# A change to a kernel

A Trainium2 kernel in raw Bass. Each change is traced through the code before it is run; then its result is given, and at the end why.

## The inputs

From the reference program:

~~~python
kernel_name = 'mk_gnn_resnorm_d2_gnn_r8_fd6dff'
_drawn_inputs = setup_inputs
def setup_inputs(seed: int=0):
    np.random.seed(seed)
    _w = jnp.asarray
    def _rec_inputs():
        import jax
        import jax.numpy as jnp
        _gk = jax.random.key(seed)
        x = -0.0009044 + 1 * jax.random.normal(jax.random.fold_in(_gk, 1), (12500, 16), jnp.float32)
        src = jax.random.randint(jax.random.fold_in(_gk, 2), (400000,), 0, 12500, jnp.int32)
        dst = jax.random.randint(jax.random.fold_in(_gk, 3), (400000,), 0, 12500, jnp.int32)
        _o = jnp.argsort(dst, stable=True)
        src = src[_o]
        dst = dst[_o]
        edge_attr_16 = 0.000189758 + 1.00013 * jax.random.normal(jax.random.fold_in(_gk, 11), (400000, 16), jnp.float32)
        edge_attr_2 = jax.random.uniform(jax.random.fold_in(_gk, 12), (400000, 2), jnp.float32, 0.0, 1)
        return (x, src, dst, edge_attr_16, edge_attr_2)
    x, src, dst, edge_attr_16, edge_attr_2 = _rec_inputs()
    def _L0_gnn_setup():
        import jax, jax.numpy as jnp
        import numpy as np
        N_NODES = 12500
        N_EDGES = 400000
        N_CH = 16
        DT_MIN, DT_MAX = (0.01, 2.0)
        EPS = 1e-06
        key = jax.random.key(seed)
        k1, k2, k3 = jax.random.split(key, 3)
        u = jax.random.normal(k1, (N_NODES, N_CH), dtype=jnp.float32)
        edge_index = jax.random.randint(k2, (2, N_EDGES), 0, N_NODES, dtype=jnp.int64)
        edge_attr = jax.random.uniform(k3, (N_EDGES, 2), dtype=jnp.float32)
        dt = jnp.full((1,), 0.2, dtype=jnp.float32)
        g = jnp.full((1,), 9.81, dtype=jnp.float32)
        return {'u': u, 'edge_index': edge_index, 'edge_attr': edge_attr, 'dt': dt, 'g': g}
    _L0_gnn_all = _L0_gnn_setup()
    _L0_gnn_in = {k: v for k, v in _L0_gnn_all.items() if k in ('dt', 'g')}
    del _L0_gnn_all
    def _L1_gnn_setup():
        import jax, jax.numpy as jnp
        import numpy as np
        N_NODES = 12500
        N_EDGES = 400000
        D_FEAT = 16
        key = jax.random.key(seed)
        k1, k2, k3 = jax.random.split(key, 3)
        x = jax.random.normal(k1, (N_NODES, D_FEAT), dtype=jnp.float32)
        edge_index = jax.random.randint(k2, (2, N_EDGES), 0, N_NODES, dtype=jnp.int64)
        edge_attr = jax.random.normal(k3, (N_EDGES, D_FEAT), dtype=jnp.float32)
        return {'x': x, 'edge_index': edge_index, 'edge_attr': edge_attr}
    _L1_gnn_all = _L1_gnn_setup()
    _L1_gnn_in = {k: v for k, v in _L1_gnn_all.items() if k in ()}
    del _L1_gnn_all
    return {'x': x, 'src': src, 'dst': dst, 'edge_attr_16': edge_attr_16, 'edge_attr_2': edge_attr_2, 'L0_gnn_dt': _L0_gnn_in['dt'], 'L0_gnn_g': _L0_gnn_in['g']}
def setup_inputs(seed=0):
    import zlib
    import numpy as np
    out = dict(_drawn_inputs(seed))
    spreads = {}
    factors = {}
    for name, (base, spread) in spreads.items():
        noise = np.random.default_rng([zlib.crc32(name.encode()), seed]).standard_normal(out[name].shape)
        drawn = base * np.exp(spread * noise) if base else spread * noise
        out[name] = jnp.asarray(drawn.astype(out[name].dtype))
    for name, factor in factors.items():
        out[name] = (out[name] * factor).astype(out[name].dtype)
    return out
~~~

## The kernel

This version passes the check below. Parts that the changes do not touch are left out, as marked.

~~~python
import concourse.bass as bass
from concourse import mybir
from contextlib import ExitStack
def gnn_kernel(nc, x, src, dst, edge_attr_16, edge_attr_2, dt_in, g_in, out):
    f32, bf16, f16, i32 = mybir.dt.float32, mybir.dt.bfloat16, mybir.dt.float16, mybir.dt.int32
    ALU = mybir.AluOpType
    ACT = mybir.ActivationFunctionType
    AX = mybir.AxisListType.X
    ds = bass.ds
    P = 128
    NODES, F = x.shape
    EDGES = src.shape[0]
    J = 25
    CH = P * J
    C = EDGES // CH
    assert C * CH == EDGES and C % 2 == 1 and C <= P and C >= 7
    LO = P // F
    HI = -(-NODES // LO)
    HB = -(-HI // 4)
    HCOL = 4 * HB
    WIN = 112
    SPL = 3
    HLV = 2
    V = 2 * F + 2
    ONE = V - 1
    PADN = NODES + 140
    XR = 125
    XC = NODES // XR
    HT = -(-HI // P)
    FULLH = NODES // LO // P
    RING = 10
    assert NODES <= 1 << 14 and WIN == 16 * 7
    EPS = 1e-5
    xparts_d = nc.dram_tensor("xparts_d", [PADN, SPL * F], bf16, kind="Internal").ap()
    rel_d = nc.dram_tensor("rel_d", [C, CH], f16, kind="Internal").ap()
# ... lines 36 to 40 left out
    with ctx:
        def sb(name, shape, dt):
            return ctx.enter_context(nc.sbuf_tensor(name, shape, dt))
        def pb(name, shape, dt):
            return ctx.enter_context(nc.psum_tensor(name, shape, dt))
        def sem(name):
            return ctx.enter_context(nc.semaphore(name))
# ... lines 48 to 55 left out
        node_of_dst = sb("node_of_dst", [P, 2, J, P], bf16)
        more_node = sb("more_node", [P, J, WIN], bf16)
        more_rel = sb("more_rel", [P, J], f32)
        dst_of_node = sb("dst_of_node", [P, 2, J, WIN], bf16)
        dst_rel = sb("dst_rel", [P, 2, J], f32)
        dst_rel2 = sb("dst_rel2", [P, J, 2], f16)
        lo_i = sb("lo_i", [P, J], i32)
        hi_i = sb("hi_i", [P, J], i32)
        hi_f = sb("hi_f", [P, 2, J], f32)
        lo_hot = sb("lo_hot", [P, J, LO], f16)
        lo_rows = sb("lo_rows", [P, J, LO, F], f16)
        dx = sb("dx", [P, J], f32)
        w = sb("w", [P, J], f32)
        x_dst = sb("x_dst", [P, J, F], f32)
        x_dst_more = sb("x_dst_more", [P, J, F], f32)
        left = sb("left", [P, J, ONE], f32)
        pay = sb("pay", [P, J, F + 1], f32)
        parts = sb("parts", [P, J, SPL, V], bf16)
        halves = sb("halves", [P, J, HLV, F], f16)
        spread = sb("spread", [P, 2, J, HLV, LO, F], f16)
        top = sb("top", [P, J], f32)
        scale = sb("scale", [P, 2, J], f32)
        unscale = sb("unscale", [P, J], f32)
        scaled = sb("scaled", [P, J, F], f32)
        hi_hot = sb("hi_hot", [P, RING, HCOL], bf16)
        dst_sum = sb("dst_sum", [P, PADN], f32)
# ... lines 82 to 87 left out
        ident = sb("ident", [P, P], f32)
        ident_b = sb("ident_b", [P, P], bf16)
        x_fin = sb("x_fin", [P, HT, P], f32)
        before = sb("before", [P, P], f32)
        ones = sb("ones", [P, P], f32)
        zeros = sb("zeros", [P, P], bf16)
        lim = sb("lim", [P, 4], f32)
# ... lines 95 to 100 left out
        gdt = sb("gdt", [P, 4], f32)
        ps_src = pb("ps_src", [P, 4, 512], f32)
        ps_x = pb("ps_x", [P, 3, 512], f32)
        ps_w = pb("ps_w", [P, 512], f32)
        PER = 10
        TPB = 512 * 4 // (P * 2)
# ... lines 107 to 111 left out
        CLEAR = (2 * XC * F, 2 * XC * F + CH)
# ... lines 113 to 128 left out
        dve_step = sem("dve_step")
# ... lines 130 to 161 left out
        win_added = sem("win_added")
        hi_hot_ready = sem("hi_hot_ready")
        hi_hot_free = sem("hi_hot_free")
# ... lines 165 to 170 left out
        more_b = sem("more_b")
        more_dhot = sem("more_dhot")
        more_sum = sem("more_sum")
        x_fin_clear = sem("x_fin_clear")
        x_fin_loaded = sem("x_fin_loaded")
        src_done = sem("src_done")
        src_in = sem("src_in")
        fin_dst = sem("fin_dst")
        fin_count = sem("fin_count")
        attr_ready = sem("attr_ready")
        fin_ps = sem("fin_ps")
        fin_free = sem("fin_free")
        var_ready = sem("var_ready")
        std_ready = sem("std_ready")
        out_ready = sem("out_ready")
        out_done = sem("out_done")
        block = ctx.enter_context(nc.Block())
        PAIRS = (C - 3) // 2
        def bc(ap, axis, n):
            u = ap.unsqueeze(axis)
            shape = list(u.shape)
            shape[axis] = n
            return u.to_broadcast(shape)
        def later(base, g, first):
            return nc.s_assert_within(base + (g - first + 1) * WIN, 0, NODES - 1,
                                      skip_runtime_bounds_check_because="windows are counted up to the one that holds the greatest dst")
        def further_span(eng, c):
            return nc.values_load_multi_w_load_instructions(more_tab[0:1, ds(c, 2)], engines=[eng.engine], min_val=0, max_val=C * (NODES // WIN))[1]
        def further_in(eng, span, body):
            first, last = span
            with eng.If(last > first):
                with eng.Fori(first, last) as g:
                    body(g, first)
        HALF = LO // 2
        ps_fin = ps_src[:, :, :].rearrange("p q n -> p (q n)")[:, 0:HT * P]
        def fin_bank(h, half):
            return [ps_x[:, 0, :], ps_x[:, 1, :], ps_x[:, 2, :], ps_w][h % 2 * 2 + half]
        big = spread[:, :, :, :, :, :].rearrange("p b j k l f -> p (b j k l f)").bitcast(f32)
        NF = HT * P
        sum_f = big[:, 0:HT * LO * V].rearrange("p (h l v) -> p h l v", h=HT, l=LO)
        rest_v = hi_hot[:, :, :].rearrange("p r c -> p (r c)").bitcast(f32)
        src_t = rest_v[:, 0:HCOL]
        u_all = rest_v[:, HCOL:HCOL + NF].rearrange("p (h m) -> p h m", h=HT)
        tmp_all = rest_v[:, HCOL + NF:HCOL + 2 * NF].rearrange("p (h m) -> p h m", h=HT)
        attr = rest_v[:, HCOL + 2 * NF:HCOL + 3 * NF].rearrange("p (h m) -> p h m", h=HT)
        stat = rest_v[:, HCOL + 3 * NF:]
        TAIL = NODES * F - FULLH * P * P
        TROW, TCOL = TAIL // P, TAIL % P
        SUM_AT, ROWS_AT = 11, 4
        PIECES = {0: ["x_of_dst"], 1: ["dst_rel", "dst_hot"], 2: ["dst_hot"], 3: ["dst_hot"], 4: ["dst_hot"], 5: ["dst_hot", "diff"],
                  6: ["pay"], 7: ["scale"], 8: ["scaled"], 9: ["left"], 10: ["parts"],
                  12: ["spread"], 13: ["spread"], 14: ["spread"], 15: ["spread"], 16: ["spread"], 17: ["spread"], 18: ["spread"],
                  19: ["spread"], 20: ["spread"], 21: ["spread"], 22: ["slope"], 23: ["window", "attr_left"], 24: ["attr_parts"]}
        FIRST_HALF = ["dst_rel", "dst_hot", "slope", "attr_left", "attr_parts"]
        FIVES = J // 5
        A_STEPS, B_STEPS = 3 + FIVES, 14 + HLV * FIVES
        NSTEP = A_STEPS + B_STEPS
        HOTS_FREE, HOTS_READY = 5, 2
        def slot(c, j):
            return (c % 2 * J + j) % RING
        @block.sync
        def _(sp):
            def load_src(c, b):
                sp.dma_start(src_i[:, b, :], src_v[ds(c, 1), :, :].rearrange("o p j -> (o p) j")).then_inc(src_loaded[b], 16)
            def load_dst(c, b):
                sp.dma_start(dst_i[:, b, :], dst_v[ds(c, 1), :, :].rearrange("o p j -> (o p) j")).then_inc(dst_loaded[b], 16)
            def load_a2(c, b):
                sp.dma_start(a2[:, b, :], a2_v[ds(c, 1), :, :].rearrange("o p j -> (o p) j")).then_inc(a2_loaded[b], 16)
            def load_a16(c, b):
                sp.dma_start(a16[:, b, :], a16_v[ds(c, 1), :, :].rearrange("o p j -> (o p) j")).then_inc(a16_loaded[b], 16)
            def load_rel(c):
                sp.dma_start(rel_all[:, :, :].rearrange("p j e -> p (j e)"), rel_d[ds(c, 1), :].to_broadcast([P, CH])).then_inc(rel_loaded, 16)
            def load_window(c, b):
                base = sp.value_load(base_tab[0:1, ds(c, 1)], min_val=0, max_val=NODES - 1)
                sp.dma_start(xwin[0:WIN, b, :], xparts_d[ds(base, WIN), :]).then_inc(win_loaded[b], 16)
# ... lines 246 to 262 left out
            def reload_src(n, b):
                sp.wait_ge(lo_ready, n + 1)
                load_src(n + 2, b)
            def reload_edges(m, b):
                sp.wait_ge(dst_hot_ready, m + 1)
                load_dst(m + 2, b)
                sp.wait_ge(slope_ready, m + 1)
                load_a2(m + 2, b)
                sp.wait_ge(node_diff_ready, m + 2)
                sp.wait_ge(attr_left_ready, m + 1)
                load_a16(m + 2, b)
                load_rel(m + 2)
                sp.wait_ge(x_dst_ready, m + 1)
                load_window(m + 2, b)
# ... lines 277 to 287 left out
            reload_src(C - 3, 0)
            sp.dma_start(gdt[:, 0:1], dt_in.rearrange("(o t) -> o t", o=1).to_broadcast([P, 1])).then_inc(x_fin_loaded, 16)
            sp.dma_start(gdt[:, 1:2], g_in.rearrange("(o t) -> o t", o=1).to_broadcast([P, 1])).then_inc(x_fin_loaded, 16)
            sp.wait_ge(x_fin_clear, 1)
            sp.dma_start(x_fin[:, 0:FULLH, :], x.rearrange("n f -> (n f)")[0:FULLH * P * P].rearrange("(h p m) -> p h m", p=P, m=P)).then_inc(x_fin_loaded, 16)
            xt = x.rearrange("n f -> (n f)")[FULLH * P * P:]
            sp.dma_start(x_fin[0:TROW, FULLH, :], xt[0:TROW * P].rearrange("(p m) -> p m", m=P)).then_inc(x_fin_loaded, 16)
            if TCOL:
                sp.dma_start(x_fin[TROW:TROW + 1, FULLH, 0:TCOL], xt[TROW * P:].rearrange("(p m) -> p m", p=1)).then_inc(x_fin_loaded, 16)
            sp.wait_ge(out_ready, 1)
            sp.dma_start(out.rearrange("n f -> (n f)")[0:FULLH * P * P].rearrange("(h p m) -> p h m", p=P, m=P), u_all[:, 0:FULLH, :]).then_inc(out_done, 16)
            ot = out.rearrange("n f -> (n f)")[FULLH * P * P:]
            sp.dma_start(ot[0:TROW * P].rearrange("(p m) -> p m", m=P), u_all[0:TROW, FULLH, :]).then_inc(out_done, 16)
            if TCOL:
                sp.dma_start(ot[TROW * P:].rearrange("(p m) -> p m", p=1), u_all[TROW:TROW + 1, FULLH, 0:TCOL]).then_inc(out_done, 16)
            sp.wait_ge(out_done, 16 * (2 + (TCOL > 0)))
        @block.gpsimd
        def _(pool):
            nc.gpsimd.iota(col_i[:, :], pattern=[[1, P]], base=0, channel_multiplier=0).then_inc(gi_done, 1)
            nc.gpsimd.iota(row_i[:, :], pattern=[[0, 1]], base=0, channel_multiplier=1).then_inc(gi_done, 1)
            nc.gpsimd.iota(col_h[:, :], pattern=[[1, HCOL]], base=0, channel_multiplier=0,
                           allow_small_or_imprecise_dtypes=True).then_inc(gi_done, 1)
            def gather(k, b, pace=None):
                pool.wait_ge(src_loaded[b], k * 16 + 16)
                pool.sem_inc(gather_begun, 1)
                for j in range(J):
                    if pace is not None and j % GROUP == 0:
                        pool.wait_ge(hi_hot_free, pace + j)
                        pool.sem_inc(gather_begun, 1)
                    nc.gpsimd.indirect_dma_start(
                        x_src[:, b, j * F:(j + 1) * F], None, x[:, :],
                        bass.IndirectOffsetOnAxis(ap=src_i[:, b, j:j + 1], axis=0)).then_inc(gathered[b], 16)
            AHEAD, GROUP = 10, 5
            for g in range(3):
                gather(g // 2, g % 2)
            with pool.Fori(0, (C - 3) // 2) as i:
                gather(i + 1, 1, i * 2 * J + (RING + AHEAD))
                gather(i + 2, 0, i * 2 * J + (RING + AHEAD + J))
            pool.wait_ge(fin_count, 1)
            nc.gpsimd.tensor_tensor(attr.rearrange("p h (l f) -> p (h l) f", f=F),
                                    sum_f.rearrange("p h l v -> p (h l) v")[:, :, F + 1:2 * F + 1],
                                    bc(stat[:, 2 * HT * LO:3 * HT * LO], 2, F), ALU.mult).then_inc(attr_ready, 1)
        @block.scalar
        def _(act):
            act.dma_start(x_rows, x.rearrange("(p n) f -> p (n f)", p=XR)).then_inc(x_loaded, 16)
            act.wait_ge(zeros_ready, 1)
            nc.scalar.copy(dst_sum[:, CLEAR[1]:PADN], zeros[:, 0:1].to_broadcast([P, PADN - CLEAR[1]])).then_inc(sums_clear, 1)
            act.wait_ge(x_loaded, 16)
            nc.scalar.copy(x_split[:, :, 0, :], x_rows.rearrange("p (n f) -> p n f", f=F)).then_inc(xpart0_ready, 1)
            act.wait_ge(xrest_ready, 1)
            nc.scalar.copy(x_split[:, :, 1, :], x_rest).then_inc(xpart1_ready, 1)
            act.wait_ge(xparts_ready, 1)
            act.dma_start(xparts_d[0:NODES, :].rearrange("(p n) q -> p (n q)", p=XR),
                          x_split.rearrange("p n k f -> p (n k f)")).then_inc(xparts_stored, 16)
            act.dma_start(xparts_d[NODES:NODES + P, :], zeros[:, 0:SPL * F]).then_inc(xparts_stored, 16)
            act.dma_start(xparts_d[NODES + P:PADN, :], zeros[0:PADN - NODES - P, 0:SPL * F]).then_inc(xparts_stored, 16)
            nc.scalar.copy(dst_sum[:, 0:CLEAR[0]], zeros[:, 0:1].to_broadcast([P, CLEAR[0]])).then_inc(sums_clear, 1)
            act.wait_ge(dst_max_ready, 1)
            nc.scalar.copy(dst_sum[:, CLEAR[0]:CLEAR[1]], zeros[:, 0:1].to_broadcast([P, CH])).then_inc(sums_clear, 1)
            def take_turned():
                for q in range(3):
                    nc.scalar.copy(further_node[0:WIN, q * TPB:(q + 1) * TPB, :], turned[0:WIN, q * TPB:(q + 1) * TPB, :])
                return nc.scalar.copy(further_node[0:WIN, J - 1, :], turned_last[0:WIN, :])
            def further_rows(n):
                base = act.value_load(base_tab[0:1, ds(n, 1)], min_val=0, max_val=NODES - 1)
                span = further_span(act, n)
                def more(g, first):
                    act.wait_ge(more_x, g + 1)
                    act.dma_start(xwin_more[0:WIN, :], xparts_d[ds(later(base, g, first), WIN), :]).then_inc(more_loaded, 16)
                    act.wait_ge(more_turned, g + 1)
                    take_turned().then_inc(more_evac, 1)
                further_in(act, span, more)
            def finish(n):
                further_rows(n)
                act.wait_ge(pay_ready, n + 1)
                nc.scalar.copy(parts[:, :, 0, 0:F + 1], pay[:, :, :]).then_inc(part0_ready, 1)
                act.wait_ge(scaled_ready, n + 1)
                nc.scalar.copy(halves[:, :, 0, :], scaled[:, :, :]).then_inc(half0_ready, 1)
                act.wait_ge(left_ready, n + 1)
                nc.scalar.copy(parts[:, :, 1, 0:F + 1], left[:, :, 0:F + 1]).then_inc(part1_ready, 1)
                act.wait_ge(lo_ready, n + 1)
                nc.scalar.copy(lo_rows[:, :, :, :], bc(lo_hot[:, :, :], 3, F)).then_inc(lo_rows_ready, 1)
            def begin(m, k, b, first=False):
                act.wait_ge(a16_loaded[b], k * 16 + 16)
                if not first:
                    act.wait_ge(win_sum_ready, m)
                nc.scalar.copy(parts[:, :, 0, F + 1:2 * F + 1], a16[:, b, :].rearrange("p (j f) -> p j f", f=F)).then_inc(attr0_ready, 1)
                act.wait_ge(attr_left_ready, m + 1)
                nc.scalar.copy(parts[:, :, 1, F + 1:2 * F + 1], left[:, :, F + 1:2 * F + 1]).then_inc(attr1_ready, 1)
            def node_hot(m, b):
                act.wait_ge(rel_loaded, m * 16 + 16)
                if not (isinstance(m, int) and m < 2):
                    act.wait_ge(x_dst_ready, m - 1)
                nc.scalar.activation(node_of_dst[:, b, :, :], rel_all[:, :, :], ACT.Abs, bias=row_neg[:, 0:1], scale=1.0).then_inc(node_diff_ready, 1)
                act.wait_ge(node_diff_ready, m + 1)
                nc.scalar.activation(node_of_dst[:, b, :, :], node_of_dst[:, b, :, :], ACT.Relu, bias=ones[:, 0:1], scale=-1.0).then_inc(node_hot_ready, 1)
            act.wait_ge(row_neg_ready, 1)
            node_hot(0, 0)
# ... lines 386 to 402 left out
            begin(C - 2, PAIRS, 1)
            finish(C - 2)
            begin(C - 1, PAIRS + 1, 0)
            finish(C - 1)
            act.wait_ge(src_done, 1)
            act.wait_ge(hi_hot_free, C * J + RING)
            for q in range(4):
                last = nc.scalar.copy(src_t[:, q * HB:(q + 1) * HB], ps_src[:, q, 0:HB])
            last.then_inc(src_in, 1)
            for n in range(2):
                act.wait_ge(var_ready, n + 1)
                nc.scalar.activation(stat[:, NF // F:2 * NF // F], stat[:, 0:NF // F], ACT.Sqrt, scale=1.0 / F, bias=lim[:, 3:4]).then_inc(std_ready, 1)
        @block.tensor
        def _(pe):
            pe.wait_ge(tab_sum, 1)
            nc.tensor.matmul(ps_w[0:1, 0:C], lim[0:C, 0:1], ident[0:C, 0:C], start=True, stop=True)
            nc.tensor.matmul(ps_w[0:1, P:P + C + 1], more_f[0:C, :], before[0:C, 0:C + 1], start=True, stop=True)
            nc.tensor.matmul(ps_w[:, 2 * P:2 * P + C], ones[0:C, :], base_diag[0:C, 0:C], start=True, stop=True).then_inc(tab_sum, 1)
            pe.wait_ge(gi_done, 3)
            for q in range(4):
                nc.tensor.matmul(ps_src[:, q, 0:HB], zeros[:, :], col_h[:, q * HB:(q + 1) * HB], start=True, stop=False)
            def turn(hots):
                for j in range(J):
                    last = nc.tensor.transpose(turned[0:WIN, j, :] if j < 3 * TPB else turned_last[0:WIN, :], hots[:, j, :], ident_b[:, :])
                return last
            def take_row(nodes, window, j):
                return nc.tensor.matmul(ps_x[:, j // PER, (j % PER) * SPL * F:(j % PER + 1) * SPL * F],
                                        nodes[0:WIN, j, :], window, start=True, stop=True)
            def take_rows(nodes, window):
                for j in range(J):
                    last = take_row(nodes, window, j)
                return last
            def take_sum(hots, j):
                return nc.tensor.matmul(ps_w[0:SPL * V, 0:WIN], parts[:, j, :, :].rearrange("p k v -> p (k v)"),
                                        hots[:, j, :], start=(j == 0), stop=(j == J - 1))
            def sums(hots):
                for j in range(J):
                    last = take_sum(hots, j)
                return last
            def x_of_dst(m, k, b):
                pe.wait_ge(win_loaded[b], k * 16 + 16)
                pe.wait_ge(node_hot_ready, m + 1)
                take_rows(node_of_dst[:, b, :, :], xwin[0:WIN, b, :]).then_inc(x_dst_ready, 1)
            def further_rows(n):
                span = further_span(pe, n)
                def more(g, first):
                    pe.wait_ge(more_hot, g + 1)
                    turn(more_node).then_inc(more_turned, 1)
                    pe.wait_ge(more_loaded, g * 16 + 16)
                    pe.wait_ge(more_evac, g + 1)
                    take_rows(further_node, xwin_more[0:WIN, :]).then_inc(more_x, 1)
                further_in(pe, span, more)
                return span
            def window_sums(n, b, span, first=False):
                pe.wait_ge(dst_hot_ready, n + 1)
                pe.wait_ge(parts_ready, n + 1)
                if not first:
                    pe.wait_ge(win_added, n)
                sums(dst_of_node[:, b, :, :]).then_inc(win_sum_ready, 1)
                def more(g, first):
                    pe.wait_ge(more_dhot, g + 1)
                    sums(more_node).then_inc(more_sum, 1)
                further_in(pe, span, more)
            def tile(c, b, j, stop, rows_of=None):
                if j % HOTS_READY == 0:
                    pe.wait_ge(hi_hot_ready, c * J + j + min(HOTS_READY, J - j))
                for q in range(4):
                    for k in range(HLV):
                        last = nc.tensor.matmul(ps_src[:, q, 0:HB], spread[:, b, j, k, :, :].rearrange("p l f -> p (l f)"),
                                                hi_hot[:, slot(b, j), q * HB:(q + 1) * HB], start=False, stop=stop and k == HLV - 1)
                    if q == 3:
                        last.then_inc(hi_hot_free, 1)
                    r = (j - ROWS_AT) * 2 + q // 2
                    if rows_of is not None and q % 2 and 0 <= r < J:
                        one = take_row(node_of_dst[:, rows_of, :, :], xwin[0:WIN, rows_of, :], r)
                        if r == J - 1:
                            one.then_inc(x_dst_ready, 1)
            def stage(c, b, k_next, finish, begin):
                if finish:
                    span = further_rows(c + 1)
                pe.wait_ge(chunk_ready, c + 1)
                for j in range(J):
                    if j == ROWS_AT and begin:
                        pe.wait_ge(win_loaded[b], k_next * 16 + 16)
                        pe.wait_ge(node_hot_ready, c + 3)
                        pe.wait_ge(x_dst_added, c + 2)
                    tile(c, b, j, not finish and j == J - 1, b if begin else None)
                    if j == SUM_AT and finish:
                        window_sums(c + 1, 1 - b, span)
            pe.wait_ge(tables_ready, 1)
            x_of_dst(0, 0, 0)
            window_sums(0, 0, further_rows(0), first=True)
            pe.wait_ge(x_dst_added, 1)
            x_of_dst(1, 0, 1)
            with pe.Fori(0, PAIRS) as i:
                for b in range(2):
                    stage(i * 2 + b, b, i + 1, True, True)
            stage(C - 3, 0, PAIRS + 1, True, True)
            stage(C - 2, 1, 0, True, False)
            stage(C - 1, 0, 0, False, False)
            nc.tensor.matmul(ps_w[0:1, 0:1], ident[:, 0:1], ident[:, 0:1], start=True, stop=True).then_inc(src_done, 1)
            for h in range(HT):
                n = min(P, HCOL - h * P)
                if h >= 2:
                    pe.wait_ge(fin_free, h - 1)
                for l in range(LO):
                    last = nc.tensor.transpose(fin_bank(h, l // HALF)[0:n, (l % HALF) * SPL * V:(l % HALF + 1) * SPL * V],
                                               dst_sum[0:SPL * V, h * P * LO + l:h * P * LO + l + (n - 1) * LO + 1:LO],
                                               ident[0:SPL * V, 0:SPL * V])
                last.then_inc(fin_dst, 1)
            pe.wait_ge(src_in, 1)
            for h in range(HT):
                n = min(P, HCOL - h * P)
                last = nc.tensor.transpose(ps_fin[0:n, h * P:(h + 1) * P], src_t[:, h * P:h * P + n], ident[:, :])
            last.then_inc(fin_ps, 1)
        @block.vector
        def _(dve):
            v = nc.vector
            count = [0]
            def step(ins):
                count[0] += 1
                ins.then_inc(dve_step, 1)
            def settle(base=0):
                dve.wait_ge(dve_step, base + count[0])
            v.memset(zeros[:, :], 0.0).then_inc(zeros_ready, 1)
            step(v.memset(ones[:, :], 1.0))
            v.memset(top[:, :], 0.0).then_inc(hi_hot_free, RING)
            v.memset(x_fin[:, FULLH, :], 0.0).then_inc(x_fin_clear, 1)
            step(v.memset(lim[:, :], 0.0))
            v.memset(dx[:, :], 0.0).then_inc(more_x, 1)
# ... lines 533 to 537 left out
            step(v.tensor_copy(row_f[:, :], row_i[:, :]))
            v.tensor_scalar(row_neg[:, :], row_i[:, :], -1.0, None, ALU.mult).then_inc(row_neg_ready, 1)
            settle()
            step(v.memset(lim[:, 3:4], EPS))
# ... lines 542 to 548 left out
            dve.wait_ge(xpart0_ready, 1)
            v.tensor_tensor(x_rest, xr, x_split[:, :, 0, :], ALU.subtract).then_inc(xrest_ready, 1)
            dve.wait_ge(xrest_ready, 1)
            dve.wait_ge(xpart1_ready, 1)
            v.tensor_tensor(x_split[:, :, 2, :], x_rest, x_split[:, :, 1, :], ALU.subtract).then_inc(xparts_ready, 1)
            dve.wait_ge(dst_all_loaded, 16)
            step(v.tensor_reduce(lim[0:C, 0:1], dst_all, AX, ALU.min))
            settle()
            v.tensor_scalar(rel_split.rearrange("c (j p) -> c j p", p=P), dst_all.rearrange("c (p j) -> c j p", j=J),
                            lim[0:C, 0:1], None, ALU.subtract).then_inc(rel_ready, 1)
            v.tensor_reduce(lim[0:C, 1:2], dst_all, AX, ALU.max).then_inc(dst_max_ready, 1)
            dve.wait_ge(dst_max_ready, 1)
            step(v.tensor_tensor(more_i[0:C, 0:1], lim[0:C, 1:2], lim[0:C, 0:1], ALU.subtract))
# ... lines 562 to 577 left out
            def x_dst_add(out_t):
                for q in range(3):
                    n = min(PER, J - q * PER)
                    yield v.tensor_reduce(out_t[:, q * PER:q * PER + n, :],
                                          ps_x[:, q, 0:n * SPL * F].rearrange("p (j k f) -> p j f k", k=SPL, f=F), AX, ALU.add)
            done = {}
            def finish(n, k, b, piece, base_step):
                def settle_here(mark=None):
                    dve.wait_ge(dve_step, base_step + (count[0] if mark is None else done[mark]))
# ... lines 587 to 594 left out
                    def more(g, first):
                        settle_here()
                        dve.wait_ge(more_a, g * 5 + 1)
                        v.tensor_scalar(more_rel[:, :], more_rel[:, :], float(-WIN), None, ALU.add).then_inc(more_a, 1)
                        dve.wait_ge(more_a, g * 5 + 2)
                        v.tensor_tensor(more_node[:, :, :], bc(more_rel[:, :], 2, WIN), bc(col_f[:, 0:WIN], 1, J), ALU.is_equal).then_inc(more_hot, 1)
                        dve.wait_ge(more_x, g + 2)
                        for ins in x_dst_add(x_dst_more):
                            ins.then_inc(more_a, 1)
                        dve.wait_ge(more_a, g * 5 + 5)
                        v.tensor_tensor(x_dst[:, :, :], x_dst[:, :, :], x_dst_more[:, :, :], ALU.add).then_inc(more_a, 1)
# ... lines 606 to 668 left out
                    def more(g, first):
                        settle_here()
                        dve.wait_ge(win_added, n + 1)
                        dve.wait_ge(more_b, g * 2 + 1)
                        v.tensor_scalar(more_rel[:, :], more_rel[:, :], float(-WIN), None, ALU.add).then_inc(more_b, 1)
                        dve.wait_ge(more_b, g * 2 + 2)
                        v.tensor_tensor(more_node[:, :, :], bc(more_rel[:, :], 2, WIN), bc(col_f[:, 0:WIN], 1, J), ALU.is_equal).then_inc(more_dhot, 1)
                        dve.wait_ge(more_sum, g + 1)
                        wn = dst_sum[0:SPL * V, ds(later(base, g, first), WIN)]
                        v.tensor_tensor(wn, wn, ps_w[0:SPL * V, 0:WIN], ALU.add).then_inc(more_b, 1)
                    further_in(dve, span, more)
                    dve.wait_ge(more_b, span[1] * 2 + 1)
            def begin(m, k, b, piece, base_step):
# ... lines 682 to 686 left out
                if piece == "dst_hot":
# ... lines 688 to 695 left out
                    if at == FIVES - 1:
                        ins.then_inc(dst_hot_ready, 1)
                    else:
                        step(ins)
                if piece == "slope":
                    dve.wait_ge(a2_loaded[b], k * 16 + 16)
                    step(v.tensor_scalar(dx[:, :], a2[:, b, 0:2 * J:2], 1e-6, None, ALU.max))
                    dve.wait_ge(dve_step, base_step + count[0])
                    step(v.reciprocal(w[:, :], dx[:, :]))
                    dve.wait_ge(dve_step, base_step + count[0])
                    v.tensor_tensor(pay[:, :, F], a2[:, b, 1:2 * J:2], w[:, :], ALU.mult).then_inc(slope_ready, 1)
                if piece == "attr_left":
                    dve.wait_ge(attr0_ready, m + 1)
                    v.tensor_tensor(left[:, :, F + 1:2 * F + 1], a16[:, b, :].rearrange("p (j f) -> p j f", f=F),
                                    parts[:, :, 0, F + 1:2 * F + 1], ALU.subtract).then_inc(attr_left_ready, 1)
                if piece == "attr_parts":
                    dve.wait_ge(attr_left_ready, m + 1)
                    dve.wait_ge(attr1_ready, m + 1)
                    v.tensor_tensor(parts[:, :, 2, F + 1:2 * F + 1], left[:, :, F + 1:2 * F + 1], parts[:, :, 1, F + 1:2 * F + 1], ALU.subtract)
            def one_hot(c, b, j):
                if j % HOTS_FREE == 0:
                    dve.wait_ge(hi_hot_free, c * J + j + min(HOTS_FREE, J - j))
                v.tensor_scalar(hi_hot[:, slot(b, j), :], col_h[:, :], hi_f[:, b, j:j + 1], scale[:, b, j:j + 1],
                                ALU.is_equal, ALU.mult).then_inc(hi_hot_ready, 1)
            def stage(c, b, k_next, k_later, tiles, does_finish, does_begin):
                base_step = start if not (does_finish or tiles) else start + A_STEPS + (c + 1) * NSTEP
                if tiles and not does_finish:
                    base_step = start + C * NSTEP
                count[0] = 0
                done.clear()
                if does_finish or tiles:
                    dve.wait_ge(dve_step, base_step)
                for j in range(J):
                    if tiles:
                        one_hot(c, b, j)
                    for piece in PIECES.get(j, []):
                        if piece in FIRST_HALF:
                            if does_begin:
                                begin(c + 2, k_later, b, piece, base_step)
                        elif does_finish:
                            finish(c + 1, k_next, 1 - b, piece, base_step)
                assert count[0] == (A_STEPS if does_begin else 0) + (B_STEPS if does_finish else 0), count
# ... lines 738 to 741 left out
            stage(-1, 1, 0, 0, False, True, True)
            with dve.Fori(0, PAIRS) as i:
                stage(i * 2, 0, i, i + 1, True, True, True)
                stage(i * 2 + 1, 1, i + 1, i + 1, True, True, True)
            stage(C - 3, 0, PAIRS, PAIRS + 1, True, True, True)
            stage(C - 2, 1, PAIRS + 1, 0, True, True, False)
            stage(C - 1, 0, 0, 0, True, False, False)
            fin = [0]
            fin_base = start + C * NSTEP
            def fstep(ins):
                fin[0] += 1
                ins.then_inc(dve_step, 1)
            def fsettle():
                dve.wait_ge(dve_step, fin_base + fin[0])
            dve.wait_ge(src_done, 1)
            dve.wait_ge(hi_hot_free, C * J + RING)
            fstep(v.memset(sum_f[:, HT - 1, :, :], 0.0))
            fsettle()
            for h in range(HT):
                n = min(P, HCOL - h * P)
                dve.wait_ge(fin_dst, h + 1)
                for half in range(2):
                    last_add = v.tensor_reduce(sum_f[0:n, h, half * HALF:(half + 1) * HALF, :],
                                               fin_bank(h, half)[0:n, 0:HALF * SPL * V].rearrange("p (l k v) -> p l v k", k=SPL, v=V),
                                               AX, ALU.add)
                    fstep(last_add) if half == 0 else last_add.then_inc(fin_free, 1)
            fsettle()
            dve.wait_ge(fin_free, HT)
            dve.wait_ge(x_fin_loaded, 16 * (4 + (TCOL > 0)))
            G = HT * LO
            nodes = lambda t: t.rearrange("p h (l f) -> p (h l) f", f=F)
            sums = sum_f.rearrange("p h l v -> p (h l) v")
            u3, x3, t3, s3 = nodes(u_all), nodes(x_fin), nodes(tmp_all), ps_fin.rearrange("p (g f) -> p g f", f=F)
            var, std, cnt, mean, rstd = (stat[:, q * G:(q + 1) * G] for q in range(5))
            def op(ins):
                fstep(ins)
                fsettle()
            op(v.tensor_scalar(cnt, sums[:, :, ONE], 1.0, None, ALU.max))
            v.reciprocal(cnt, cnt).then_inc(fin_count, 1)
            op(v.tensor_scalar(gdt[:, 2:3], gdt[:, 0:1], 0.01, 2.0, ALU.max, ALU.min))
            op(v.tensor_scalar(gdt[:, 3:4], gdt[:, 2:3], -1.0, None, ALU.mult))
            op(v.tensor_scalar(mean, sums[:, :, F], gdt[:, 1:2], None, ALU.mult))
            dve.wait_ge(fin_ps, 1)
            op(v.tensor_tensor(t3, sums[:, :, 0:F], s3, ALU.subtract))
            op(v.tensor_tensor(t3, t3, x3, ALU.mult))
            op(v.tensor_tensor(t3, t3, bc(mean, 2, F), ALU.add))
            op(v.scalar_tensor_tensor(t3, t3, gdt[:, 3:4], x3, ALU.mult, ALU.add))
            op(v.tensor_tensor(u3, x3, t3, ALU.add))
            def layer_norm():
                op(v.tensor_reduce(mean, u3, AX, ALU.add))
                op(v.tensor_scalar(mean, mean, 1.0 / F, None, ALU.mult))
                op(v.tensor_tensor(u3, u3, bc(mean, 2, F), ALU.subtract))
                op(v.tensor_tensor(t3, u3, u3, ALU.mult))
                v.tensor_reduce(var, t3, AX, ALU.add).then_inc(var_ready, 1)
            layer_norm()
            dve.wait_ge(std_ready, 1)
            op(v.reciprocal(rstd, std))
            op(v.tensor_tensor(u3, u3, bc(rstd, 2, F), ALU.mult))
            dve.wait_ge(attr_ready, 1)
            op(v.tensor_tensor(u3, u3, nodes(attr), ALU.add))
            layer_norm()
            dve.wait_ge(std_ready, 2)
            op(v.reciprocal(rstd, std))
            v.tensor_tensor(u3, u3, bc(rstd, 2, F), ALU.mult).then_inc(out_ready, 1)
_INS = ['x', 'src', 'dst', 'edge_attr_16', 'edge_attr_2', 'L0_gnn_dt', 'L0_gnn_g']
def kernel(**inputs):
    import numpy as _np
    import concourse.bacc as _bacc
    from concourse import mybir as _mybir
    from concourse.bass_utils import run_bass_kernel_spmd as _run
    nc = _bacc.Bacc("TRN2", target_bir_lowering=False, num_devices=1)
    arrays, args = {}, []
    for name in _INS:
        a = _np.ascontiguousarray(inputs[name])
        arrays[f"in_{name}_dram"] = a
        args.append(nc.dram_tensor(f"in_{name}_dram", a.shape, _mybir.dt.from_np(a.dtype), kind="ExternalInput").ap())
    out = nc.dram_tensor("out_0_dram", inputs['x'].shape, _mybir.dt.float32, kind="ExternalOutput").ap()
    gnn_kernel(nc, *args, out)
    r = _run(nc, [arrays], core_ids=[0])
    return r.results[0]["out_0_dram"]
~~~

## The check

Each version is built for the chip and then run in the instruction-level simulator with its race detector on. The run must end, and the outputs must be finite and agree with the reference within bounds. A version can fail by a data race, a semaphore race, a deadlock, NaN or inf, wrong values, a read of memory that it has not written, or a refusal by the build. The simulator fills memory that was never written with NaN and refuses most reads of bytes that still belong to an earlier tile.

## Change 1, to the kernel above

~~~diff
--- before.py
+++ after.py
@@ -63,7 +63,9 @@
         hi_i = sb("hi_i", [P, J], i32)
         hi_f = sb("hi_f", [P, 2, J], f32)
         lo_hot = sb("lo_hot", [P, J, LO], f16)
-        lo_rows = sb("lo_rows", [P, J, LO, F], f16)
+        SPREAD = J * HLV * LO * F
+        spread_lo = sb("spread_lo", [P, 2 * SPREAD + J * LO * F], f16)
+        lo_rows = spread_lo[:, 2 * SPREAD:].rearrange("p (j l f) -> p j l f", l=LO, f=F)
         dx = sb("dx", [P, J], f32)
         w = sb("w", [P, J], f32)
         x_dst = sb("x_dst", [P, J, F], f32)
@@ -72,7 +74,7 @@
         pay = sb("pay", [P, J, F + 1], f32)
         parts = sb("parts", [P, J, SPL, V], bf16)
         halves = sb("halves", [P, J, HLV, F], f16)
-        spread = sb("spread", [P, 2, J, HLV, LO, F], f16)
+        spread = spread_lo[:, 0:2 * SPREAD].rearrange("p (b j k l f) -> p b j k l f", b=2, j=J, k=HLV, l=LO)
         top = sb("top", [P, J], f32)
         scale = sb("scale", [P, 2, J], f32)
         unscale = sb("unscale", [P, J], f32)
@@ -174,7 +176,9 @@
         x_fin_clear = sem("x_fin_clear")
         x_fin_loaded = sem("x_fin_loaded")
         src_done = sem("src_done")
-        src_in = sem("src_in")
+        src_in = [sem("src_in_act"), sem("src_in_dve")]
+        centred = sem("centred")
+        squared = sem("squared")
         fin_dst = sem("fin_dst")
         fin_count = sem("fin_count")
         attr_ready = sem("attr_ready")
@@ -205,15 +209,21 @@
         ps_fin = ps_src[:, :, :].rearrange("p q n -> p (q n)")[:, 0:HT * P]
         def fin_bank(h, half):
             return [ps_x[:, 0, :], ps_x[:, 1, :], ps_x[:, 2, :], ps_w][h % 2 * 2 + half]
-        big = spread[:, :, :, :, :, :].rearrange("p b j k l f -> p (b j k l f)").bitcast(f32)
+        big = spread_lo[:, SPREAD:].bitcast(f32)
         NF = HT * P
         sum_f = big[:, 0:HT * LO * V].rearrange("p (h l v) -> p h l v", h=HT, l=LO)
         rest_v = hi_hot[:, :, :].rearrange("p r c -> p (r c)").bitcast(f32)
         src_t = rest_v[:, 0:HCOL]
         u_all = rest_v[:, HCOL:HCOL + NF].rearrange("p (h m) -> p h m", h=HT)
         tmp_all = rest_v[:, HCOL + NF:HCOL + 2 * NF].rearrange("p (h m) -> p h m", h=HT)
-        attr = rest_v[:, HCOL + 2 * NF:HCOL + 3 * NF].rearrange("p (h m) -> p h m", h=HT)
-        stat = rest_v[:, HCOL + 3 * NF:]
+        attr = dst_of_node[:, :, :, :].rearrange("p b j e -> p (b j e)").bitcast(f32)[:, 0:NF].rearrange("p (h m) -> p h m", h=HT)
+        known = node_of_dst[:, :, :, :].rearrange("p b j e -> p (b j e)").bitcast(f32)[:, 0:NF].rearrange("p (h m) -> p h m", h=HT)
+        stat = big[:, HT * LO * V:HT * LO * V + 5 * HT * LO]
+        H2 = HT // 2
+        def stats(q, i=None):
+            lo, hi = {None: (0, HT), 0: (0, H2), 1: (H2, HT)}[i]
+            return stat[:, q * HT * LO + lo * LO:q * HT * LO + hi * LO]
+        TURN_AT, PART_AT = 2, 5
         TAIL = NODES * F - FULLH * P * P
         TROW, TCOL = TAIL // P, TAIL % P
         SUM_AT, ROWS_AT = 11, 4
@@ -294,13 +304,16 @@
             sp.dma_start(x_fin[0:TROW, FULLH, :], xt[0:TROW * P].rearrange("(p m) -> p m", m=P)).then_inc(x_fin_loaded, 16)
             if TCOL:
                 sp.dma_start(x_fin[TROW:TROW + 1, FULLH, 0:TCOL], xt[TROW * P:].rearrange("(p m) -> p m", p=1)).then_inc(x_fin_loaded, 16)
+            out_rows = out.rearrange("n f -> (n f)")[0:FULLH * P * P].rearrange("(h p m) -> p h m", p=P, m=P)
             sp.wait_ge(out_ready, 1)
-            sp.dma_start(out.rearrange("n f -> (n f)")[0:FULLH * P * P].rearrange("(h p m) -> p h m", p=P, m=P), u_all[:, 0:FULLH, :]).then_inc(out_done, 16)
+            sp.dma_start(out_rows[:, 0:H2, :], u_all[:, 0:H2, :]).then_inc(out_done, 16)
+            sp.wait_ge(out_ready, 2)
+            sp.dma_start(out_rows[:, H2:FULLH, :], u_all[:, H2:FULLH, :]).then_inc(out_done, 16)
             ot = out.rearrange("n f -> (n f)")[FULLH * P * P:]
             sp.dma_start(ot[0:TROW * P].rearrange("(p m) -> p m", m=P), u_all[0:TROW, FULLH, :]).then_inc(out_done, 16)
             if TCOL:
                 sp.dma_start(ot[TROW * P:].rearrange("(p m) -> p m", p=1), u_all[TROW:TROW + 1, FULLH, 0:TCOL]).then_inc(out_done, 16)
-            sp.wait_ge(out_done, 16 * (2 + (TCOL > 0)))
+            sp.wait_ge(out_done, 16 * (3 + (TCOL > 0)))
         @block.gpsimd
         def _(pool):
             nc.gpsimd.iota(col_i[:, :], pattern=[[1, P]], base=0, channel_multiplier=0).then_inc(gi_done, 1)
@@ -406,12 +419,17 @@
             finish(C - 1)
             act.wait_ge(src_done, 1)
             act.wait_ge(hi_hot_free, C * J + RING)
-            for q in range(4):
-                last = nc.scalar.copy(src_t[:, q * HB:(q + 1) * HB], ps_src[:, q, 0:HB])
-            last.then_inc(src_in, 1)
+            for q in (0, 2):
+                nc.scalar.copy(src_t[:, q * HB:(q + 1) * HB], ps_src[:, q, 0:HB]).then_inc(src_in[0], 1)
+            def half(t, i):
+                return t[:, 0:H2, :] if i == 0 else t[:, H2:HT, :]
             for n in range(2):
-                act.wait_ge(var_ready, n + 1)
-                nc.scalar.activation(stat[:, NF // F:2 * NF // F], stat[:, 0:NF // F], ACT.Sqrt, scale=1.0 / F, bias=lim[:, 3:4]).then_inc(std_ready, 1)
+                for i in range(2):
+                    act.wait_ge(centred, n * 2 + i + 1)
+                    nc.scalar.activation(half(tmp_all, i), half(u_all, i), ACT.Square).then_inc(squared, 1)
+                for i in range(2):
+                    act.wait_ge(var_ready, n * 2 + i + 1)
+                    nc.scalar.activation(stats(1, i), stats(0, i), ACT.Sqrt, scale=1.0 / F, bias=lim[:, 3:4]).then_inc(std_ready, 1)
         @block.tensor
         def _(pe):
             pe.wait_ge(tab_sum, 1)
@@ -477,6 +495,17 @@
                         one = take_row(node_of_dst[:, rows_of, :, :], xwin[0:WIN, rows_of, :], r)
                         if r == J - 1:
                             one.then_inc(x_dst_ready, 1)
+            def turn_sums(h):
+                n = min(P, HCOL - h * P)
+                if h == 0:
+                    pe.wait_ge(win_added, C)
+                if h >= 2:
+                    pe.wait_ge(fin_free, h - 1)
+                for l in range(LO):
+                    last = nc.tensor.transpose(fin_bank(h, l // HALF)[0:n, (l % HALF) * SPL * V:(l % HALF + 1) * SPL * V],
+                                               dst_sum[0:SPL * V, h * P * LO + l:h * P * LO + l + (n - 1) * LO + 1:LO],
+                                               ident[0:SPL * V, 0:SPL * V])
+                last.then_inc(fin_dst, 1)
             def stage(c, b, k_next, finish, begin):
                 if finish:
                     span = further_rows(c + 1)
@@ -489,6 +518,8 @@
                     tile(c, b, j, not finish and j == J - 1, b if begin else None)
                     if j == SUM_AT and finish:
                         window_sums(c + 1, 1 - b, span)
+                    if not finish and 0 <= j - TURN_AT < HT:
+                        turn_sums(j - TURN_AT)
             pe.wait_ge(tables_ready, 1)
             x_of_dst(0, 0, 0)
             window_sums(0, 0, further_rows(0), first=True)
@@ -503,18 +534,11 @@
             nc.tensor.matmul(ps_w[0:1, 0:1], ident[:, 0:1], ident[:, 0:1], start=True, stop=True).then_inc(src_done, 1)
             for h in range(HT):
                 n = min(P, HCOL - h * P)
-                if h >= 2:
-                    pe.wait_ge(fin_free, h - 1)
-                for l in range(LO):
-                    last = nc.tensor.transpose(fin_bank(h, l // HALF)[0:n, (l % HALF) * SPL * V:(l % HALF + 1) * SPL * V],
-                                               dst_sum[0:SPL * V, h * P * LO + l:h * P * LO + l + (n - 1) * LO + 1:LO],
-                                               ident[0:SPL * V, 0:SPL * V])
-                last.then_inc(fin_dst, 1)
-            pe.wait_ge(src_in, 1)
-            for h in range(HT):
-                n = min(P, HCOL - h * P)
-                last = nc.tensor.transpose(ps_fin[0:n, h * P:(h + 1) * P], src_t[:, h * P:h * P + n], ident[:, :])
-            last.then_inc(fin_ps, 1)
+                q = (h * P + n - 1) // HB
+                pe.wait_ge(src_in[0], q // 2 + 1)
+                if q:
+                    pe.wait_ge(src_in[1], (q + 1) // 2)
+                nc.tensor.transpose(ps_fin[0:n, h * P:(h + 1) * P], src_t[:, h * P:h * P + n], ident[:, :]).then_inc(fin_ps, 1)
         @block.vector
         def _(dve):
             v = nc.vector
@@ -745,7 +769,6 @@
                 stage(i * 2 + 1, 1, i + 1, i + 1, True, True, True)
             stage(C - 3, 0, PAIRS, PAIRS + 1, True, True, True)
             stage(C - 2, 1, PAIRS + 1, 0, True, True, False)
-            stage(C - 1, 0, 0, 0, True, False, False)
             fin = [0]
             fin_base = start + C * NSTEP
             def fstep(ins):
@@ -753,11 +776,10 @@
                 ins.then_inc(dve_step, 1)
             def fsettle():
                 dve.wait_ge(dve_step, fin_base + fin[0])
-            dve.wait_ge(src_done, 1)
-            dve.wait_ge(hi_hot_free, C * J + RING)
-            fstep(v.memset(sum_f[:, HT - 1, :, :], 0.0))
-            fsettle()
-            for h in range(HT):
+            def op(ins):
+                fstep(ins)
+                fsettle()
+            def part_sums(h):
                 n = min(P, HCOL - h * P)
                 dve.wait_ge(fin_dst, h + 1)
                 for half in range(2):
@@ -765,44 +787,61 @@
                                                fin_bank(h, half)[0:n, 0:HALF * SPL * V].rearrange("p (l k v) -> p l v k", k=SPL, v=V),
                                                AX, ALU.add)
                     fstep(last_add) if half == 0 else last_add.then_inc(fin_free, 1)
+            dve.wait_ge(dve_step, fin_base)
+            for j in range(J):
+                one_hot(C - 1, 0, j)
+                if j == 0:
+                    dve.wait_ge(hi_hot_free, (C - 1) * J + RING)
+                    fstep(v.memset(sum_f[:, HT - 1, :, :], 0.0))
+                if j == PART_AT:
+                    fsettle()
+                if 0 <= j - PART_AT < HT:
+                    part_sums(j - PART_AT)
+            G = HT * LO
+            nodes = lambda t: t.rearrange("p h (l f) -> p (h l) f", f=F)
+            sums = sum_f.rearrange("p h l v -> p (h l) v")
+            def blocks(t, i):
+                return nodes(t if i is None else t[:, 0:H2, :] if i == 0 else t[:, H2:HT, :])
+            cnt, mean = stats(2), stats(3)
+            k3, x3 = nodes(known), nodes(x_fin)
             fsettle()
             dve.wait_ge(fin_free, HT)
             dve.wait_ge(x_fin_loaded, 16 * (4 + (TCOL > 0)))
-            G = HT * LO
-            nodes = lambda t: t.rearrange("p h (l f) -> p (h l) f", f=F)
-            sums = sum_f.rearrange("p h l v -> p (h l) v")
-            u3, x3, t3, s3 = nodes(u_all), nodes(x_fin), nodes(tmp_all), ps_fin.rearrange("p (g f) -> p g f", f=F)
-            var, std, cnt, mean, rstd = (stat[:, q * G:(q + 1) * G] for q in range(5))
-            def op(ins):
-                fstep(ins)
-                fsettle()
             op(v.tensor_scalar(cnt, sums[:, :, ONE], 1.0, None, ALU.max))
             v.reciprocal(cnt, cnt).then_inc(fin_count, 1)
             op(v.tensor_scalar(gdt[:, 2:3], gdt[:, 0:1], 0.01, 2.0, ALU.max, ALU.min))
             op(v.tensor_scalar(gdt[:, 3:4], gdt[:, 2:3], -1.0, None, ALU.mult))
             op(v.tensor_scalar(mean, sums[:, :, F], gdt[:, 1:2], None, ALU.mult))
-            dve.wait_ge(fin_ps, 1)
-            op(v.tensor_tensor(t3, sums[:, :, 0:F], s3, ALU.subtract))
-            op(v.tensor_tensor(t3, t3, x3, ALU.mult))
-            op(v.tensor_tensor(t3, t3, bc(mean, 2, F), ALU.add))
-            op(v.scalar_tensor_tensor(t3, t3, gdt[:, 3:4], x3, ALU.mult, ALU.add))
-            op(v.tensor_tensor(u3, x3, t3, ALU.add))
-            def layer_norm():
-                op(v.tensor_reduce(mean, u3, AX, ALU.add))
-                op(v.tensor_scalar(mean, mean, 1.0 / F, None, ALU.mult))
-                op(v.tensor_tensor(u3, u3, bc(mean, 2, F), ALU.subtract))
-                op(v.tensor_tensor(t3, u3, u3, ALU.mult))
-                v.tensor_reduce(var, t3, AX, ALU.add).then_inc(var_ready, 1)
-            layer_norm()
-            dve.wait_ge(std_ready, 1)
-            op(v.reciprocal(rstd, std))
-            op(v.tensor_tensor(u3, u3, bc(rstd, 2, F), ALU.mult))
-            dve.wait_ge(attr_ready, 1)
-            op(v.tensor_tensor(u3, u3, nodes(attr), ALU.add))
-            layer_norm()
-            dve.wait_ge(std_ready, 2)
-            op(v.reciprocal(rstd, std))
-            v.tensor_tensor(u3, u3, bc(rstd, 2, F), ALU.mult).then_inc(out_ready, 1)
+            op(v.tensor_tensor(k3, sums[:, :, 0:F], x3, ALU.mult))
+            op(v.tensor_tensor(k3, k3, bc(mean, 2, F), ALU.add))
+            op(v.scalar_tensor_tensor(k3, k3, gdt[:, 3:4], x3, ALU.mult, ALU.add))
+            op(v.tensor_tensor(k3, x3, k3, ALU.add))
+            dve.wait_ge(src_done, 1)
+            dve.wait_ge(hi_hot_free, C * J + RING)
+            for q in (1, 3):
+                v.tensor_copy(src_t[:, q * HB:(q + 1) * HB], ps_src[:, q, 0:HB]).then_inc(src_in[1], 1)
+            for i in range(2):
+                dve.wait_ge(fin_ps, H2 if i == 0 else HT)
+                got = ps_fin.rearrange("p (h m) -> p h m", m=P)
+                op(v.scalar_tensor_tensor(blocks(tmp_all, i), blocks(got, i), gdt[:, 2:3], blocks(x_fin, i), ALU.mult, ALU.mult))
+                op(v.tensor_tensor(blocks(u_all, i), blocks(known, i), blocks(tmp_all, i), ALU.add))
+            for n in range(2):
+                if n:
+                    dve.wait_ge(attr_ready, 1)
+                    for i in range(2):
+                        op(v.tensor_tensor(blocks(u_all, i), blocks(u_all, i), blocks(attr, i), ALU.add))
+                for i in range(2):
+                    op(v.tensor_reduce(stats(3, i), blocks(u_all, i), AX, ALU.add))
+                    op(v.tensor_scalar(stats(3, i), stats(3, i), 1.0 / F, None, ALU.mult))
+                    v.tensor_tensor(blocks(u_all, i), blocks(u_all, i), bc(stats(3, i), 2, F), ALU.subtract).then_inc(centred, 1)
+                for i in range(2):
+                    dve.wait_ge(squared, n * 2 + i + 1)
+                    v.tensor_reduce(stats(0, i), blocks(tmp_all, i), AX, ALU.add).then_inc(var_ready, 1)
+                for i in range(2):
+                    dve.wait_ge(std_ready, n * 2 + i + 1)
+                    op(v.reciprocal(stats(4, i), stats(1, i)))
+                    ins = v.tensor_tensor(blocks(u_all, i), blocks(u_all, i), bc(stats(4, i), 2, F), ALU.mult)
+                    op(ins) if n == 0 else ins.then_inc(out_ready, 1)
 _INS = ['x', 'src', 'dst', 'edge_attr_16', 'edge_attr_2', 'L0_gnn_dt', 'L0_gnn_g']
 def kernel(**inputs):
     import numpy as _np
~~~

### Trace

1. Hunks in order. Constants: P=128, F=16, J=25, C=125, LO=8, HI=1563, HB=391, HCOL=1564, HT=13, H2=6, V=34, FULLH=12, NF=1664, RING=10.
- `spread` and `lo_rows` become views of one `spread_lo`; SPREAD=6400 f16.
- `src_in` splits into two; `centred` and `squared` are new.
- `big` = `spread_lo[:, SPREAD:]`; `attr` aliases `dst_of_node`, `known` aliases `node_of_dst`, `stat` moves into `big`.
- SP stores in two stages; `out_done` waits for one more DMA.
- ACT copies banks 0 and 2, then Square and Sqrt by halves.
- PE: `turn_sums(h)` moves into the last stage at j=2..14; final transposes wait per bank and each increments `fin_ps`.
- DVE: last stage inlined with `part_sums` at j=5..17, copies banks 1 and 3, epilogue by halves.

2. Shapes. `big` holds (6400+3200)/2 = 4800 f32. `sum_f` takes 13·8·34 = 3536, `stat` runs to 3536+520 = 4056, which fits. `attr` has 2·25·112/2 = 2800 f32 and `known` 3200 f32, both above 1664. `rest_v` has 7820 f32 and needs 1564+3328. SBUF total is unchanged.

3. Is `sum_f` written over live `spread`? Floats 0..3200 of `big` are half b=1, last read by PE tiles of chunk 123. The memset waits `hi_hot_free >= 124·25+10 = 3110`: 10 initial plus 3100 tiles of chunks 0..123. That covers it. Floats 3200..4056 are `lo_rows`, written by ACT in `finish(C-1)` and read by the DVE "spread" pieces, whose waits are left out. Chunk 124 reads b=0 only, which lies outside `big`.

4. Can the last stage deadlock? PE `tile(124,0,j)` at even j needs `hi_hot_ready >= 3100+j+2`; DVE `one_hot` at j%5==0 needs `hi_hot_free >= 3100+j+5`, meaning tiles through j-6 done. PE `turn_sums(2)` after tile 4 waits `fin_free >= 1`, given by `part_sums(0)` after `one_hot` 5. That one_hot needs 3110, met already. In general `turn_sums(h)` after tile h+2 needs `part_sums(h-2)` at DVE j=h+3, and `part_sums(h)` at j=h+5 needs `turn_sums(h)`, which needs one_hots to at most h+3. At j=10 DVE needs tiles through 4, at j=20 through 14; tile 14 needs one_hot 15 and `turn_sums(11)`, hence `part_sums(9)` at j=14. No cycle forms.

5. `turn_sums(0)` reads `dst_sum` after `win_added >= 125`. The increment line is left out; the printed `dve.wait_ge(win_added, n + 1)` gives 125 for n=124. Further-window adds signal `more_b`, which PE does not wait on. A sorted chunk of 3200 edges spans about 100 nodes against WIN=112, so such windows are rare, and PE's `chunk_ready >= 125` wait sits in front as well, with its increment left out. `turn_sums(1)` writes `ps_w` after the same wait, and the `ps_x` banks were last read in `finish(C-1)`, earlier in that DVE stage.

6. The `src_done` matmul writes `ps_w[0:1, 0:1]`. Who reads `ps_w` last? `fin_bank(h,1)` is `ps_w` for odd h, so `part_sums(11)`. PE's last wait is in `turn_sums(12)`: `fin_free >= 11`, covering `part_sums(0..10)` only. Is `part_sums(11)` ordered otherwise? It issues at DVE j=16. PE's tile 24 waits `hi_hot_ready >= 3125`, incremented on completion of `one_hot` 24, which follows `part_sums(11)` and `part_sums(12)` in the DVE queue. The Trainium skill's PSUM page calls the VectorE queue strict FIFO, without stating completion order. Eight later DVE instructions with semaphore waits lie between, so this looks ordered through `hi_hot_ready`.

7. Final transposes write `ps_fin`, columns h·128.., which aliases `ps_src`: bank = h//4. Banks 0..3 still hold the source sums until copied: ACT copies q=0,2 and DVE q=1,3. The wait covers the bank q holding the last column read from `src_t`. Is the written bank already evacuated?
- h=0: q=127//391=0, writes bank 0, waits `src_in[0] >= 1`: copied.
- h=3: q=511//391=1, waits both at 1, writes bank 0.
- h=4: q=639//391=1, writes bank 1, `src_in[1] >= 1`: copied.
- h=6: q=895//391=2, `src_in[0] >= 2`.
- h=8: q=1151//391=2, writes bank 2, copied.
- h=9: q=1279//391=3, `src_in[1] >= 2`.
- h=12: n=28, q=1563//391=3, writes bank 3, copied.
Every write follows its bank's copy.

8. DVE reads `got` half 0 after `fin_ps >= 6`: blocks h=0..5, columns 0..767, that is bank 0 and columns 0..255 of bank 1. After the sixth increment PE goes on to h=6 and h=7, which write `ps_fin` columns 768..1023, bank 1 columns 256..511, on all 128 partitions. What orders these against the DVE read? h=6 waits `src_in[0] >= 2` and `src_in[1] >= 1`; h=7 (q=1023//391=2) waits the same. Neither depends on the `scalar_tensor_tensor`, and DVE waits only for 6, not 8. The read increments `dve_step`, on which PE never waits. So TensorE writes and a VectorE read touch bank 1, same quadrants, with no order either way. The Trainium skill's PSUM page states that two engines on one bank and quadrant collide even at disjoint columns, and that guarding must go by bank. On timing, DVE first runs its two copies and may observe a value above 6, but `src_in[1] >= 1` comes from the first copy, and no wait demands 8. The passing code had one `fin_ps` increment after all 13 transposes. This is an unordered PSUM bank conflict.

9. Remaining accesses. ACT on banks 0 and 2 and DVE on banks 1 and 3 are disjoint. Block h=12 partitions 28..127 of bank 3 hold matmul-written sums in columns 0..127, so they are written bytes. `known` overwrites `node_of_dst` after `fin_free >= 13`, which follows PE's last `take_row` through `fin_dst`. Pool writes `attr` after `fin_count`, behind PE's `window_sums(124)`. `u_all` and `tmp_all` overwrite `hi_hot` after `hi_hot_free >= 3135`.

10. Same-engine neighbours. `reciprocal(cnt, cnt)` signals `fin_count`. Square writes `tmp_all` half i after `centred`, which follows the settled read in the add. In round n=1 Square overwrites `tmp_all` read by the round-0 reduce; ACT waited `var_ready` 1 and 2 before. `stats(3,i)` is rewritten in round 1 after the centring op, ordered via `centred`, `squared`. The `u_all` multiply follows `std_ready`, downstream of Square. `out_ready` 1 and 2 match halves 0..5 and 6..12; `out_done` counts 4 DMAs with TCOL = 3392%128 = 64.

11. Arithmetic. Old: 2x − dt·((S − s)·x + mean). New: known = 2x − dt·(S·x + mean), plus dt·s·x. Equal. `scalar_tensor_tensor` takes one PSUM input, which is legal.

12. Weighing. No deadlock, bad shape or wrong value appears. The fault from step 8 stands in the printed lines: the half-0 read of bank 1 is unordered against transposes h=6 and h=7. The `ps_w` and further-window questions are weaker and would also be races. A pass remains possible if the detector compares bytes only or credits the observed semaphore value. The forecast is a data race by PSUM bank conflict.

Verdict before the run: it fails with a data race (chance of passing: 30 in 100).

### Result

The version failed with a data race.

~~~text
PsumBankConflict: PSUM bank conflict (core 0): DVE READ(ps_src) and the earlier PE WRITE(ps_src) both use PSUM bank 1, partitions 0-31, and nothing orders them: the earlier instruction is PE instruction #31370 and engine DVE is only synchronized with PE instructions through #31368.
Prior Instruction I-3598 :  PE Matmult wait:S[src_in_dve]>=1 out=[dt.float32@ps_src_set+896:[[2048, 128], [1, 128]]] in=[dt.float32@ident_set:[[128, 128], [1, 128]], dt.float32@hi_hot_set+896:[[7820, 128], [1, 128]]] start_tensor_calc=True stop_tensor_calc=True is_transpose=True tile_size=(128, 128) tile_position=(0, 0)  update:S[fin_ps]++1
Current Instruction I-4937 : DVE TensorScalarPtr wait:S[fin_ps]>=6 out=[dt.float32@hi_hot_set+3228:[[7820, 128], [1, 768]]] in=[dt.float32@ps_src_set:[[2048, 128], [1, 768]], dt.float32@gdt_set+2:[[4, 128], [1, 1]], dt.float32@x_fin_set:[[1664, 128], [1, 768]]] op0=AluOpType.mult reverse0=False op1=AluOpType.mult reverse1=False apply_transpose=False is_tensor_scalar_addr=False is_scalar_tensor_tensor=True is_tensor_tensor_scan=False negate_second_output=False  update:S[dve_step]++1
~~~

## Trying a fix

Step 8 found this. PE #31370 writes `ps_src_set+896`, block h=7; DVE's `S[fin_ps]>=6` covers only #31368, h=5. The half-0 read shares bank 1 with h=6 and h=7. A repair must wait for every block of its last bank: eight.

~~~diff
--- before.py
+++ after.py
@@ -822,5 +822,5 @@
                 v.tensor_copy(src_t[:, q * HB:(q + 1) * HB], ps_src[:, q, 0:HB]).then_inc(src_in[1], 1)
             for i in range(2):
-                dve.wait_ge(fin_ps, H2 if i == 0 else HT)
+                dve.wait_ge(fin_ps, -(-H2 // 4) * 4 if i == 0 else HT)
                 got = ps_fin.rearrange("p (h m) -> p h m", m=P)
                 op(v.scalar_tensor_tensor(blocks(tmp_all, i), blocks(got, i), gdt[:, 2:3], blocks(x_fin, i), ALU.mult, ALU.mult))
~~~

The first wait becomes 8, so all transposes into banks 0 and 1 precede the half-0 read, and h=8 to 12 write only banks 2 and 3. Transposes 6 and 7 need `src_in[0]` at 2 and `src_in[1]` at 1, neither behind this wait, so no deadlock arises. The second half already waits for 13. The remaining risk is an epilogue fault that the abort hid; the Square, Sqrt and store handshakes appear ordered. Chance of passing: 88 in 100.

The patched version passed the check.

The run confirms that waiting for 8 orders the half-0 read and that no fault follows in the simulator; the patched version was not run on a chip. It cures the fault with only the order needed, giving up the overlap of that read with transposes 6 and 7. "A repair must wait for every block of its last bank: eight" is too strong: the split itself, `H2 = HT // 2`, could instead fall on a bank boundary, or TensorE could wait for the half-0 read before transposes 6 and 7.

## Why change 1 failed

Two engines must not touch one PSUM bank and quadrant at once, even at disjoint columns; the rule comes from the Trainium skill's PSUM page. Before the change, the one `fin_ps` increment after all 13 transposes protected the read. The result on a chip could be wrong: for accesses that overlap in time, the page reports a collision error and mostly wrong data for the colliding reader.

The trace in hindsight. Step 8 decided it, and it holds. Step 4's chain holds on recount: tile 14 follows `turn_sums(11)`, which waits `fin_free >= 10` and so needs `part_sums(9)` at j=14. Its bound for even j is off only at j=24, where `min(HOTS_READY, J - j)` makes the wait 3125, the value that step 6 uses. Step 6 miscounts in its last sentence: nine DVE instructions lie between `part_sums(11)` and `one_hot` 24, namely `one_hot` 17 to 23 and the two reduces of `part_sums(12)`, and only `one_hot` 20 and `part_sums(12)` have waits in front of them. Neither slip touches the verdict. Steps 3 and 5 rested on left-out waits and increments, and step 6 closed on likely ordering through `hi_hot_ready`. The patched version keeps the `ps_w` and further-window lines unchanged, so the simulator found no race there. That says nothing of the further-window adds if no chunk needed one, but the printed lines order them: `turn_sums(0)` follows tile 2, whose wait `hi_hot_ready >= 3104` needs `one_hot` calls that stand behind `dve.wait_ge(more_b, span[1] * 2 + 1)` in the DVE queue. The doubt in step 12, a byte-only detector, is settled: it checks by bank and quadrant.

To carry over. When one completion wait on matmul or transpose output is split so that VectorE or ScalarE reads part of a PSUM tensor early, map the early read and the remaining TensorE writes to 2 KiB banks and 32-partition quadrants. Every write to a bank and quadrant that the read touches must be ordered, either before the read, as the longer wait does, or after it, by a wait on TensorE. Where the split falls on a bank boundary, no later write shares a bank with the read.
